# A change to a kernel

A Trainium2 kernel in raw Bass. Each change is traced through the code before it is run; then its result is given, and at the end why.

## The inputs

From the reference program:

~~~python
kernel_name = 'mk_conv_preact_d1_conv_nhwc256_868303'
_drawn_inputs = setup_inputs
def setup_inputs(seed: int = 0):
    np.random.seed(seed)
    _w = jnp.asarray
    def _rec_inputs():
        import jax
        import jax.numpy as jnp
        _gk = jax.random.key(seed)
        x = 7.22e-05 + 1 * jax.random.normal(jax.random.fold_in(_gk, 1), (32, 32, 32, 256), jnp.float32)
        return x
    x = _rec_inputs()
    def _L0_conv_setup():
        import jax, jax.numpy as jnp
        import numpy as np
        C = 256
        key = jax.random.key(seed)
        ks = jax.random.split(key, 9)
        B, H, W = (32, 32, 32)
        s = C ** (-0.5)
        inputs = jax.random.normal(ks[0], (B, H, W, C), jnp.float32)
        Wq = jax.random.normal(ks[1], (C, C), jnp.float32) * s
        Wk = jax.random.normal(ks[2], (C, C), jnp.float32) * s
        Wv = jax.random.normal(ks[3], (C, C), jnp.float32) * s
        Wo = jax.random.normal(ks[4], (C, C), jnp.float32) * s
        bq = jnp.zeros((C,), jnp.float32)
        bk = jnp.zeros((C,), jnp.float32)
        bv = jnp.zeros((C,), jnp.float32)
        bo = jnp.zeros((C,), jnp.float32)
        return {'inputs': inputs, 'Wq': Wq, 'bq': bq, 'Wk': Wk, 'bk': bk, 'Wv': Wv, 'bv': bv, 'Wo': Wo, 'bo': bo}
    _L0_conv_all = _L0_conv_setup()
    _L0_conv_in = {k: v for k, v in _L0_conv_all.items() if k in ('Wq', 'bq', 'Wk', 'bk', 'Wv', 'bv', 'Wo', 'bo', )}
    del _L0_conv_all
    return {
        "x": x,
        "L0_conv_Wq": _L0_conv_in["Wq"],
        "L0_conv_bq": _L0_conv_in["bq"],
        "L0_conv_Wk": _L0_conv_in["Wk"],
        "L0_conv_bk": _L0_conv_in["bk"],
        "L0_conv_Wv": _L0_conv_in["Wv"],
        "L0_conv_bv": _L0_conv_in["bv"],
        "L0_conv_Wo": _L0_conv_in["Wo"],
        "L0_conv_bo": _L0_conv_in["bo"],
    }
def setup_inputs(seed=0):
    import zlib
    import numpy as np
    out = dict(_drawn_inputs(seed))
    spreads = {'L0_conv_bq': (0.0, 0.8),
     'L0_conv_bk': (0.0, 0.8),
     'L0_conv_bv': (0.0, 0.1),
     'L0_conv_bo': (0.0, 0.1)}
    factors = {}
    for name, (base, spread) in spreads.items():
        noise = np.random.default_rng([zlib.crc32(name.encode()), seed]).standard_normal(out[name].shape)
        drawn = base * np.exp(spread * noise) if base else spread * noise
        out[name] = jnp.asarray(drawn.astype(out[name].dtype))
    for name, factor in factors.items():
        out[name] = (out[name] * factor).astype(out[name].dtype)
    return out
~~~

## The kernel

This version passes the check below.

~~~python
from contextlib import ExitStack
import concourse.bass as bass
from concourse import mybir
F32 = mybir.dt.float32
F32R = mybir.dt.float32r
ALU = mybir.AluOpType
ACT = mybir.ActivationFunctionType
AX_X = mybir.AxisListType.X
P = 128
GROUPS = 32
EPS = 1e-5
def attention_kernel(nc, x, x_turned, wq, bq, wk, bk, wv, bv, wo, bo, out):
    B, H, W, C = x.shape
    N = H * W
    T = N // P
    K = C // P
    CH = 2
    Q = N // CH
    TQ = Q // P
    GC = C // GROUPS
    PIECE = 2
    NP = T // PIECE
    SQ = 32
    NQ = P // SQ
    NG = SQ // GC
    QB = Q // SQ
    SB = 4
    VC = C + 2
    SCALE = float(C) ** -0.5
    x_v = x.rearrange("b h w c -> b (h w) c").rearrange("b (p t) c -> b p t c", t=T)
    out_v = out.rearrange("b h w c -> b (h w) c").rearrange("b (p t) c -> b p t c", t=T)
    with ExitStack() as ctx:
        def sb(name, shape, dt=F32):
            return ctx.enter_context(nc.sbuf_tensor(name, shape, dt))
        def sem(name):
            return ctx.enter_context(nc.semaphore(name))
        def banks(name, n):
            return [ctx.enter_context(nc.psum_tensor(f"{name}{i}", [P, 512], F32)) for i in range(n)]
        ps_s = banks("ps_s", SB)
        ps_o = banks("ps_o", TQ)
        ps_g = [ps_o[0], ps_o[1], ps_s[2], ps_s[3]]
        ps_turn = [ps_o[0], ps_o[1], ps_s[2]]
        ps_a, ps_vo, ps_gb, ps_ob = ps_s[0], ps_s[1], ps_s[3], ps_o[3]
        ident = sb("ident", [P, P])
        ones = sb("ones", [P, P])
        minus_half = sb("minus_half", [P, NG])
        a_hi = sb("a_hi", [P, K, C], F32R)
        a_lo = sb("a_lo", [P, K, C], F32R)
        vo_hi = sb("vo_hi", [P, K, C], F32R)
        vo_lo = sb("vo_lo", [P, K, C], F32R)
        g_bias = sb("g_bias", [P, K])
        out_bias = sb("out_bias", [P, C])
        x_t = sb("x_t", [P, K, N])
        h_hi = sb("h_hi", [P, K, N], F32R)
        h_lo = sb("h_lo", [P, K, N], F32R)
        g_hi = sb("g_hi", [P, K, N], F32R)
        g_lo = sb("g_lo", [P, K, N], F32R)
        v_hi = sb("v_hi", [P, T, VC], F32R)
        v_lo = sb("v_lo", [P, T, C], F32R)
        bn_parts = sb("bn_parts", [P, K, 2, 6])
        chan = sb("chan", [P, 2, SQ])
        chan_turned = sb("chan_turned", [P, 2, SQ])
        mean_sum = sb("mean_sum", [P, NG])
        dev = sb("dev", [P, NG, GC])
        dev2 = sb("dev2", [P, NG, GC])
        spread = sb("spread", [P, NG, GC])
        var_sum = sb("var_sum", [P, NG])
        g_var = sb("g_var", [P, NG])
        group_stats = sb("group_stats", [P, 2, NG])
        norm = sb("norm", [P, 2, SQ])
        s_buf = [sb(f"s_buf{c}", [P, T, Q]) for c in range(CH)]
        p_hi = [sb(f"p_hi{c}", [P, T, Q], F32R) for c in range(CH)]
        p_lo = [sb(f"p_lo{c}", [P, T, Q], F32R) for c in range(CH)]
        top2 = sb("top2", [P, 2, Q])
        top_turned = sb("top_turned", [P, Q])
        part_max = sb("part_max", [P, QB])
        parts = sb("parts", [SQ, NQ, QB])
        query_max = sb("query_max", [P, QB])
        row_max = sb("row_max", [P, Q])
        rden = sb("rden", [P, T])
        o_buf = [sb(f"o_buf{c}", [P, TQ, C]) for c in range(CH)]
        raw = s_buf[1][:, 0:4, :].rearrange("p w (k n) -> p w k n", k=K)
        turned = s_buf[1][:, 4:7, :].rearrange("p w (k n) -> p w k n", k=K)
        tail = s_buf[1][:, 7, :]
        bq_col, bv_col = tail[:, 0:K], tail[:, K:2 * K]
        bo_row = tail[0:1, 8:8 + C]
        bv_wide = o_buf[1][:, 0, 0:K * P].rearrange("p (k n) -> p k n", k=K)
        wqk_in = sem("wqk_in")
        wvo_in = sem("wvo_in")
        const_step = sem("const_step")
        w_turned_ps = sem("w_turned_ps")
        w_turned = sem("w_turned")
        bv_ready = sem("bv_ready")
        fold_ps = sem("fold_ps")
        fold_hi = sem("fold_hi")
        fold_done = sem("fold_done")
        x_copied = [sem(f"x_copied{c}") for c in range(CH)]
        xt_landed = [sem(f"xt_landed{k}") for k in range(K)]
        bn_done = sem("bn_done")
        chan_done = sem("chan_done")
        chan_turned_done = sem("chan_turned_done")
        mean_step = sem("mean_step")
        spread_step = sem("spread_step")
        var_done = sem("var_done")
        rstd_done = sem("rstd_done")
        norm_done = sem("norm_done")
        h_done = sem("h_done")
        h_hi_done = sem("h_hi_done")
        h_lo_done = sem("h_lo_done")
        g_ps = sem("g_ps")
        g_hi_done = sem("g_hi_done")
        g_lo_done = sem("g_lo_done")
        v_ps = sem("v_ps")
        v_hi_done = sem("v_hi_done")
        v_lo_done = sem("v_lo_done")
        s_ps = sem("s_ps")
        s_out = sem("s_out")
        top_step = sem("top_step")
        top_turned_done = sem("top_turned_done")
        part_max_done = sem("part_max_done")
        parts_gathered = sem("parts_gathered")
        query_max_done = sem("query_max_done")
        row_max_done = sem("row_max_done")
        diff_done = sem("diff_done")
        p_hi_done = sem("p_hi_done")
        p_done = sem("p_done")
        p_lo_done = sem("p_lo_done")
        o_ps = sem("o_ps")
        rden_done = sem("rden_done")
        o_out = sem("o_out")
        stored = [sem(f"stored{c}") for c in range(CH)]
        block = ctx.enter_context(nc.Block())
        def after(eng, semaphore, value):
            if not isinstance(value, int) or value > 0:
                eng.wait_ge(semaphore, value)
        def nothing(*_):
            pass
        def images(eng, body):
            body(0, True, False)
            with eng.Fori(1, B - 1) as b:
                body(b, False, False)
            body(B - 1, False, True)
        @block.sync
        def _(sp):
            def load_turned(b):
                after(sp, h_lo_done, b * 2)
                for k in range(K):
                    sp.dma_start(x_t[:, k, :], x_turned[b, k * P:(k + 1) * P, :]).then_inc(xt_landed[k], 16)
            def residual(b, c):
                after(sp, x_copied[c], b * 16)
                sp.dma_start(out_v[b, :, c * TQ:(c + 1) * TQ, :],
                             x_v[b, :, c * TQ:(c + 1) * TQ, :]).then_inc(x_copied[c], 16)
            def load_weight(n, w, landed):
                sp.dma_start(raw[:, n, :, :], w.rearrange("(k p) n -> p k n", p=P)).then_inc(landed, 16)
            load_weight(0, wq, wqk_in)
            load_weight(1, wk, wqk_in)
            with nc.allow_non_contiguous_dma(reason="a short vector, once"):
                sp.dma_start(bq_col, bq.rearrange("(k p) -> p k", p=P)).then_inc(wqk_in, 16)
            load_turned(0)
            load_weight(2, wv, wvo_in)
            load_weight(3, wo, wvo_in)
            with nc.allow_non_contiguous_dma(reason="a short vector, once"):
                sp.dma_start(bv_col, bv.rearrange("(k p) -> p k", p=P)).then_inc(wvo_in, 16)
            sp.dma_start(bo_row, bo.rearrange("(a n) -> a n", a=1)).then_inc(wvo_in, 16)
            residual(0, 0)
            residual(0, 1)
            def body(b, first, last):
                if not last:
                    load_turned(b + 1)
                    residual(b + 1, 0)
                    residual(b + 1, 1)
            images(sp, body)
            after(sp, x_copied[0], 16 * B)
            after(sp, x_copied[1], 16 * B)
            after(sp, stored[0], 16 * B)
            after(sp, stored[1], 16 * B)
        @block.gpsimd
        def _(pool):
            pool.memset(ident[:], 0.0).then_inc(const_step, 1)
            pool.memset(chan[:], 0.0).then_inc(const_step, 1)
            pool.memset(ones[:], 1.0).then_inc(const_step, 1)
            pool.memset(minus_half[:], -0.5).then_inc(const_step, 1)
            pool.memset(v_hi[:, :, C:C + 1].bitcast(F32), 1.0).then_inc(const_step, 1)
            pool.memset(v_hi[:, :, C + 1:VC].bitcast(F32), 0.0).then_inc(const_step, 1)
            pool.wait_ge(const_step, 6)
            pool.affine_select(out=ident[:], in_=ident[:], compare_op=ALU.not_equal, fill=1.0, base=0,
                               pattern=[[-1, P]], channel_multiplier=1).then_inc(const_step, 1)
            def store(b, c):
                after(pool, x_copied[c], b * 16 + 16)
                after(pool, o_out, b * 8 + (4 * c + 4))
                pool.dma_start(out_v[b, :, c * TQ:(c + 1) * TQ, :], o_buf[c][:],
                               accum_op=ALU.add).then_inc(stored[c], 16)
            def inverse_std(b):
                pool.wait_ge(var_done, b + 1)
                pool.tensor_tensor(group_stats[:, 1, :], g_var[:], minus_half[:], ALU.pow).then_inc(rstd_done, 1)
            inverse_std(0)
            def body(b, first, last):
                if not first:
                    store(b - 1, 1)
                if not last:
                    inverse_std(b + 1)
                store(b, 0)
            images(pool, body)
            store(B - 1, 1)
        @block.scalar
        def _(act):
            def h_parts(b):
                after(act, s_ps, b * 16)
                for k in range(K):
                    act.wait_ge(h_done, b * 2 + (k + 1))
                    nc.scalar.activation(h_hi[:, k, :], x_t[:, k, :], ACT.Copy).then_inc(h_hi_done, 1)
            def g_part(b, i):
                act.wait_ge(g_ps, b * 4 + (i + 1))
                c, k = i // 2, i % 2
                nc.scalar.activation(g_hi[:, k, c * Q:(c + 1) * Q], ps_g[i][:], ACT.Identity,
                                     bias=g_bias[:, k:k + 1]).then_inc(g_hi_done, 1)
            def v_part(b, i):
                act.wait_ge(v_ps, b * 4 + (i + 1))
                nc.scalar.activation(v_hi[:, 2 * i:2 * i + 2, 0:C], ps_g[i][:].rearrange("p (t n) -> p t n", t=2),
                                     ACT.Copy).then_inc(v_hi_done, 1)
            def scores_out(b, c, m):
                after(act, p_lo_done, b * 8 + (4 * c + m // PIECE + 1 - 8))
                act.wait_ge(s_ps, b * 16 + (8 * c + m + 1))
                nc.scalar.activation(s_buf[c][:, m, :], ps_s[(8 * c + m) % SB][:], ACT.Copy).then_inc(s_out, 1)
            def exponentials_hi(b, c, i):
                rows = slice(i * PIECE, (i + 1) * PIECE)
                if i == 0:
                    after(act, o_ps, b * 8 + (4 * c + 4 - 8))
                act.wait_ge(diff_done, b * 8 + (4 * c + i + 1))
                nc.scalar.activation(p_hi[c][:, rows, :], s_buf[c][:, rows, :], ACT.Exp,
                                     scale=SCALE).then_inc(p_hi_done, 1)
            def exponentials(b, c, i):
                piece = s_buf[c][:, i * PIECE:(i + 1) * PIECE, :]
                nc.scalar.activation(piece, piece, ACT.Exp, scale=SCALE).then_inc(p_done, 1)
            act.wait_ge(fold_ps, 1)
            nc.scalar.activation(a_hi[:], ps_a[:].rearrange("p (k n) -> p k n", k=K), ACT.Copy).then_inc(fold_hi, 1)
            h_parts(0)
            act.wait_ge(fold_ps, 3)
            nc.scalar.activation(vo_hi[:], ps_vo[:].rearrange("p (k n) -> p k n", k=K), ACT.Copy).then_inc(fold_hi, 1)
            act.wait_ge(fold_done, 2)
            for i in range(4):
                g_part(0, i)
            def softmax_beside(b, c, project):
                for i in range(NP - 1):
                    exponentials_hi(b, c, i)
                    if i == 1:
                        project(2)
                    exponentials(b, c, i)
                    if i == 0:
                        project(0)
                        project(1)
                    elif i == 1:
                        project(3)
            def last_exponentials(b, c):
                exponentials_hi(b, c, NP - 1)
                exponentials(b, c, NP - 1)
            def body(b, first, last):
                scores_out(b, 0, 0)
                if not first:
                    last_exponentials(b - 1, 1)
                for m in range(1, T):
                    scores_out(b, 0, m)
                if first:
                    for i in range(4):
                        v_part(b, i)
                softmax_beside(b, 0, nothing if first else (lambda i: v_part(b, i)))
                scores_out(b, 1, 0)
                last_exponentials(b, 0)
                for m in range(1, T):
                    scores_out(b, 1, m)
                if not last:
                    h_parts(b + 1)
                softmax_beside(b, 1, nothing if last else (lambda i: g_part(b + 1, i)))
            images(act, body)
            last_exponentials(B - 1, 1)
        @block.vector
        def _(dve):
            def channel_stats(b):
                for i in range(4):
                    h, k = i // 2, i % 2
                    if h == 0:
                        dve.wait_ge(xt_landed[k], b * 16 + 16)
                    nc.vector.bn_stats(bn_parts[:, k, h, :], x_t[:, k, h * Q:(h + 1) * Q]).then_inc(bn_done, 1)
            def channel_sums(b):
                for k in range(K):
                    nc.vector.bn_aggr(chan[:, :, k], bn_parts[:, k, :, :]).then_inc(chan_done, 1)
            def by_group(buf):
                return buf[:].unsqueeze(2).broadcast_to([P, NG, GC])
            def group_means(b):
                dve.wait_ge(chan_done, b * 2 + 2)
                nc.vector.transpose(chan_turned[:].rearrange("p s c -> p (s c)"),
                                    chan[:].rearrange("p s c -> p (s c)")).then_inc(chan_turned_done, 1)
                dve.wait_ge(chan_turned_done, b + 1)
                nc.vector.tensor_reduce(mean_sum[:], chan_turned[:, 0, :].rearrange("p (g c) -> p g c", c=GC), AX_X,
                                        ALU.add).then_inc(mean_step, 1)
            def group_spread(b):
                dve.wait_ge(mean_step, b * 2 + 1)
                nc.vector.scalar_tensor_tensor(out=dev[:], in0=by_group(mean_sum), scalar=-1.0 / GC,
                                               in1=chan_turned[:, 0, :].rearrange("p (g c) -> p g c", c=GC),
                                               op0=ALU.mult, op1=ALU.add).then_inc(spread_step, 1)
                nc.vector.tensor_scalar(group_stats[:, 0, :], mean_sum[:], 1.0 / GC, None,
                                        ALU.mult).then_inc(mean_step, 1)
                dve.wait_ge(spread_step, b * 4 + 1)
                nc.vector.tensor_tensor(dev2[:], dev[:], dev[:], ALU.mult).then_inc(spread_step, 1)
                dve.wait_ge(spread_step, b * 4 + 2)
                nc.vector.tensor_tensor(spread[:], chan_turned[:, 1, :].rearrange("p (g c) -> p g c", c=GC), dev2[:],
                                        ALU.add).then_inc(spread_step, 1)
            def group_variance(b):
                dve.wait_ge(spread_step, b * 4 + 3)
                nc.vector.tensor_reduce(var_sum[:], spread[:], AX_X, ALU.add).then_inc(spread_step, 1)
                dve.wait_ge(spread_step, b * 4 + 4)
                nc.vector.tensor_scalar(g_var[:], var_sum[:], 1.0 / GC, EPS, ALU.mult, ALU.add).then_inc(var_done, 1)
            def turn_back(b):
                dve.wait_ge(mean_step, b * 2 + 2)
                dve.wait_ge(rstd_done, b + 1)
                nc.vector.transpose(norm[:].rearrange("p s (g c) -> p (s g) c", c=GC),
                                    group_stats[:].rearrange("p s g -> p (s g)").unsqueeze(2)
                                    .broadcast_to([P, 2 * NG, GC])).then_inc(norm_done, 1)
            def normalise(b):
                dve.wait_ge(norm_done, b + 1)
                for k in range(K):
                    nc.vector.tensor_scalar(x_t[:, k, :], x_t[:, k, :], norm[:, 0, k:k + 1], norm[:, 1, k:k + 1],
                                            ALU.subtract, ALU.mult).then_inc(h_done, 1)
            def h_rest(b, k):
                dve.wait_ge(h_hi_done, b * 2 + (k + 1))
                nc.vector.tensor_tensor(h_lo[:, k, :], x_t[:, k, :], h_hi[:, k, :].bitcast(F32),
                                        ALU.subtract).then_inc(h_lo_done, 1)
            def g_rest(b, i):
                c, k = i // 2, i % 2
                cols = slice(c * Q, (c + 1) * Q)
                dve.wait_ge(g_hi_done, b * 4 + (i + 1))
                nc.vector.scalar_tensor_tensor(out=g_lo[:, k, cols], in0=ps_g[i][:], scalar=g_bias[:, k:k + 1],
                                               in1=g_hi[:, k, cols].bitcast(F32), op0=ALU.add,
                                               op1=ALU.subtract).then_inc(g_lo_done, 1)
            def v_rest(b, i):
                dve.wait_ge(v_hi_done, b * 4 + (i + 1))
                nc.vector.tensor_tensor(v_lo[:, 2 * i:2 * i + 2, :], ps_g[i][:].rearrange("p (t n) -> p t n", t=2),
                                        v_hi[:, 2 * i:2 * i + 2, 0:C].bitcast(F32), ALU.subtract).then_inc(v_lo_done, 1)
            def maxima(b, c, step):
                s, top = s_buf[c], top2[:, 0, :]
                left, right, to, tiles = ((s[:, 0:2, :], s[:, 2:4, :], top2[:], 4),
                                          (top2[:], s[:, 4:6, :], top2[:], 6),
                                          (top, top2[:, 1, :], top, 6),
                                          (top, s[:, 6, :], top, 7),
                                          (top, s[:, 7, :], top, 8))[step]
                if step:
                    dve.wait_ge(top_step, b * 10 + (5 * c + step))
                dve.wait_ge(s_out, b * 16 + (8 * c + tiles))
                nc.vector.tensor_tensor(to, left, right, ALU.max).then_inc(top_step, 1)
            def part_maxima(b, c):
                dve.wait_ge(top_step, b * 10 + (5 * c + 5))
                nc.vector.transpose(top_turned[:], top2[:, 0, :]).then_inc(top_turned_done, 1)
                dve.wait_ge(top_turned_done, b * 2 + (c + 1))
                nc.vector.tensor_reduce(part_max[:], top_turned[:].rearrange("p (i k) -> p i k", k=SQ), AX_X,
                                        ALU.max).then_inc(part_max_done, 1)
            def query_maxima(b, c):
                dve.wait_ge(part_max_done, b * 2 + (c + 1))
                for a in range(NQ):
                    nc.vector.tensor_copy(parts[:, a, :], part_max[a * SQ:(a + 1) * SQ, :]).then_inc(parts_gathered, 1)
                dve.wait_ge(parts_gathered, (b * 2 + (c + 1)) * NQ)
                for a in range(NQ):
                    nc.vector.tensor_reduce(query_max[a * SQ:(a + 1) * SQ, :], parts[:].rearrange("p a i -> p i a"),
                                            AX_X, ALU.max).then_inc(query_max_done, 1)
            def row_maxima(b, c):
                dve.wait_ge(query_max_done, (b * 2 + (c + 1)) * NQ)
                nc.vector.transpose(row_max[:].rearrange("p (i k) -> p i k", k=SQ),
                                    query_max[:].unsqueeze(2).broadcast_to([P, QB, SQ])).then_inc(row_max_done, 1)
            def difference(b, c, i):
                piece = s_buf[c][:, i * PIECE:(i + 1) * PIECE, :]
                if i == 0:
                    dve.wait_ge(row_max_done, b * 2 + (c + 1))
                nc.vector.tensor_tensor(piece, piece, row_max[:].unsqueeze(1).broadcast_to([P, PIECE, Q]),
                                        ALU.subtract).then_inc(diff_done, 1)
            def p_rest(b, c, i):
                rows = slice(i * PIECE, (i + 1) * PIECE)
                if i == 0:
                    after(dve, o_ps, b * 8 + (4 * c + 4 - 8))
                dve.wait_ge(p_done, b * 8 + (4 * c + i + 1))
                nc.vector.tensor_tensor(p_lo[c][:, rows, :], s_buf[c][:, rows, :], p_hi[c][:, rows, :].bitcast(F32),
                                        ALU.subtract).then_inc(p_lo_done, 1)
            def finish(b, c, j):
                t = c * TQ + j
                dve.wait_ge(o_ps, b * 8 + (4 * c + j + 1))
                nc.vector.reciprocal(rden[:, t:t + 1], ps_o[j][:, C:C + 1]).then_inc(rden_done, 1)
                if j == 0:
                    dve.wait_ge(fold_done, 4)
                    after(dve, stored[c], b * 16)
                dve.wait_ge(rden_done, b * 8 + (4 * c + j + 1))
                nc.vector.scalar_tensor_tensor(out=o_buf[c][:, j, :], in0=ps_o[j][:, 0:C], scalar=rden[:, t:t + 1],
                                               in1=out_bias[:], op0=ALU.mult, op1=ALU.add).then_inc(o_out, 1)
            def turned_out(n):
                dve.wait_ge(w_turned_ps, n + 1)
                nc.vector.tensor_copy(turned[:, n, :, :],
                                      ps_turn[n][:].rearrange("p (k n) -> p k n", k=K)).then_inc(w_turned, 1)
            def fold_rest(n, hi, lo, ps):
                dve.wait_ge(fold_hi, n + 1)
                nc.vector.tensor_tensor(lo[:], ps[:].rearrange("p (k n) -> p k n", k=K),
                                        hi[:].bitcast(F32), ALU.subtract).then_inc(fold_done, 1)
            turned_out(0)
            turned_out(1)
            channel_stats(0)
            dve.wait_ge(const_step, 7)
            dve.wait_ge(bn_done, 4)
            channel_sums(0)
            fold_rest(0, a_hi, a_lo, ps_a)
            dve.wait_ge(fold_ps, 2)
            nc.vector.tensor_copy(g_bias[:], ps_gb[:, 0:K]).then_inc(fold_done, 1)
            group_means(0)
            group_spread(0)
            group_variance(0)
            turned_out(2)
            dve.wait_ge(wvo_in, 16 * 4)
            dve.wait_ge(const_step, 7)
            for j in range(K):
                nc.vector.tensor_scalar(bv_wide[:, j, :], ones[:], bv_col[:, j:j + 1], None, ALU.mult).then_inc(bv_ready, 1)
            turn_back(0)
            normalise(0)
            for k in range(K):
                h_rest(0, k)
            fold_rest(1, vo_hi, vo_lo, ps_vo)
            dve.wait_ge(fold_ps, 4)
            nc.vector.tensor_copy(out_bias[:], ps_ob[:, 0:C]).then_inc(fold_done, 1)
            for i in range(4):
                g_rest(0, i)
            def softmax_beside(b, c, finish_tile, h_next, project, next_stats, next_sums):
                part_maxima(b, c)
                finish_tile(0)
                query_maxima(b, c)
                finish_tile(1)
                row_maxima(b, c)
                h_next(0)
                h_next(1)
                difference(b, c, 0)
                difference(b, c, 1)
                finish_tile(2)
                difference(b, c, 2)
                next_stats()
                project(0)
                next_sums()
                finish_tile(3)
                project(1)
                p_rest(b, c, 0)
                project(2)
                difference(b, c, 3)
                project(3)
                p_rest(b, c, 1)
                p_rest(b, c, 2)
                p_rest(b, c, 3)
            def body(b, first, last):
                def next_stats():
                    channel_stats(b + 1)
                    dve.wait_ge(bn_done, b * 4 + 8)
                for step in range(5):
                    maxima(b, 0, step)
                if first:
                    next_stats()
                    for i in range(4):
                        v_rest(b, i)
                    channel_sums(b + 1)
                    softmax_beside(b, 0, nothing, nothing, nothing, nothing, nothing)
                elif last:
                    softmax_beside(b, 0, lambda j: finish(b - 1, 1, j), nothing, lambda i: v_rest(b, i),
                                   nothing, nothing)
                else:
                    softmax_beside(b, 0, lambda j: finish(b - 1, 1, j), nothing, lambda i: v_rest(b, i),
                                   next_stats, lambda: channel_sums(b + 1))
                if not last:
                    group_means(b + 1)
                    group_spread(b + 1)
                maxima(b, 1, 0)
                if not last:
                    group_variance(b + 1)
                maxima(b, 1, 1)
                if not last:
                    turn_back(b + 1)
                maxima(b, 1, 2)
                if not last:
                    normalise(b + 1)
                maxima(b, 1, 3)
                maxima(b, 1, 4)
                softmax_beside(b, 1, lambda j: finish(b, 0, j), nothing if last else (lambda k: h_rest(b + 1, k)),
                               nothing if last else (lambda i: g_rest(b + 1, i)), nothing, nothing)
            images(dve, body)
            for j in range(TQ):
                finish(B - 1, 1, j)
        @block.tensor
        def _(pe):
            def product(ps, pairs, sem_done, start=True, stop=True):
                for n, (stationary, moving) in enumerate(pairs):
                    last = nc.tensor.matmul(ps, stationary, moving, start=start and n == 0,
                                            stop=stop and n == len(pairs) - 1)
                if sem_done is not None:
                    last.then_inc(sem_done, 1)
            wq_t, wk_t, wv_t = (turned[:, n, :, :] for n in range(3))
            wo_sb = raw[:, 3, :, :]
            def turn_weight(n):
                for j in range(K):
                    for k in range(K):
                        last = nc.tensor.transpose(ps_turn[n][:, j * C + k * P:j * C + (k + 1) * P],
                                                   raw[:, n, k, j * P:(j + 1) * P], ident[:])
                last.then_inc(w_turned_ps, 1)
            def fold(ps, left_t, right):
                for k in range(K):
                    product(ps[:, k * C:(k + 1) * C],
                            [(left_t[:, j, k * P:(k + 1) * P], right[:, j, :]) for j in range(K)],
                            fold_ps if k == K - 1 else None)
            def project_g(b):
                pe.wait_ge(h_hi_done, b * 2 + 2)
                pe.wait_ge(h_lo_done, b * 2 + 2)
                for i in range(4):
                    c, k = i // 2, i % 2
                    if i < 2:
                        after(pe, o_out, b * 8 + (i + 1 - 8))
                    elif i == 2:
                        after(pe, s_out, b * 16)
                    rows, cols = slice(k * P, (k + 1) * P), slice(c * Q, (c + 1) * Q)
                    product(ps_g[i][:], [(a[:, kk, rows], h[:, kk, cols]) for kk in range(K)
                                             for a, h in ((a_hi, h_hi), (a_hi, h_lo), (a_lo, h_hi))], g_ps)
            def project_v(b):
                for i in range(4):
                    if i < 2:
                        after(pe, o_out, b * 8 + (i + 1 - 4))
                    elif i == 2:
                        pe.wait_ge(s_out, b * 16 + 8)
                    for tt in range(2):
                        cols = slice((2 * i + tt) * P, (2 * i + tt + 1) * P)
                        product(ps_g[i][:, tt * C:(tt + 1) * C],
                                [(h[:, kk, cols], w[:, kk, :]) for kk in range(K)
                                 for h, w in ((h_hi, vo_hi), (h_hi, vo_lo), (h_lo, vo_hi))],
                                v_ps if tt == 1 else None)
            def scores(b, c, m):
                if m == 0:
                    pe.wait_ge(g_lo_done, b * 4 + (2 * c + 2))
                if m in (2, 3):
                    pe.wait_ge(v_lo_done if c else g_lo_done, b * 4 + (m + 1))
                after(pe, s_out, b * 16 + (8 * c + m + 1 - SB))
                rows, cols = slice(m * P, (m + 1) * P), slice(c * Q, (c + 1) * Q)
                product(ps_s[(8 * c + m) % SB][:], [(h[:, kk, rows], g[:, kk, cols]) for kk in range(K)
                                                    for h, g in ((h_hi, g_hi), (h_hi, g_lo), (h_lo, g_hi))], s_ps)
            def attend(b, c, j):
                if j == 0:
                    pe.wait_ge(v_lo_done, b * 4 + 4)
                if j >= 2:
                    after(pe, o_out, b * 8 + (4 * c + j + 1 - 4))
                ps, cols = ps_o[j], slice(j * P, (j + 1) * P)
                for m in range(T):
                    if j == 0 and m % PIECE == 0:
                        pe.wait_ge(p_lo_done, b * 8 + (4 * c + m // PIECE + 1))
                    nc.tensor.matmul(ps[:, 0:VC], p_hi[c][:, m, cols], v_hi[:, m, :], start=m == 0, stop=False)
                    nc.tensor.matmul(ps[:, 0:C], p_hi[c][:, m, cols], v_lo[:, m, :], start=False, stop=False)
                    last = nc.tensor.matmul(ps[:, 0:VC], p_lo[c][:, m, cols], v_hi[:, m, :], start=False,
                                            stop=m == T - 1)
                last.then_inc(o_ps, 1)
            pe.wait_ge(wqk_in, 16 * 3)
            pe.wait_ge(const_step, 7)
            turn_weight(0)
            turn_weight(1)
            pe.wait_ge(w_turned, 2)
            fold(ps_a, wq_t, wk_t)
            for k in range(K):
                product(ps_gb[:, k:k + 1], [(wk_t[:, j, k * P:(k + 1) * P], bq_col[:, j:j + 1]) for j in range(K)],
                        fold_ps if k == K - 1 else None)
            pe.wait_ge(wvo_in, 16 * 4)
            turn_weight(2)
            pe.wait_ge(w_turned, 3)
            fold(ps_vo, wv_t, wo_sb)
            pe.wait_ge(bv_ready, K)
            product(ps_ob[:, 0:C], [(bv_wide[:, j, :], wo_sb[:, j, :]) for j in range(K)]
                    + [(ones[0:1, :], bo_row)], fold_ps)
            pe.wait_ge(fold_done, 2)
            project_g(0)
            pe.wait_ge(fold_done, 4)
            def body(b, first, last):
                for m in range(T):
                    scores(b, 0, m)
                if not first:
                    for j in range(TQ):
                        attend(b - 1, 1, j)
                project_v(b)
                for m in range(T):
                    scores(b, 1, m)
                for j in range(TQ):
                    attend(b, 0, j)
                if not last:
                    project_g(b + 1)
            images(pe, body)
            for j in range(TQ):
                attend(B - 1, 1, j)
_INS = ['x'] + [f'L0_conv_{n}' for n in ('Wq', 'bq', 'Wk', 'bk', 'Wv', 'bv', 'Wo', 'bo')]
_OUTS = [((32, 32, 32, 256), 'float32')]
def kernel(**inputs):
    import numpy as _np
    import concourse.bacc as _bacc
    from concourse import mybir as _mybir
    from concourse.bass_utils import run_bass_kernel_spmd as _run
    nc = _bacc.Bacc("TRN2", target_bir_lowering=False, num_devices=1)
    arrays, args = {}, []
    for name in _INS:
        a = _np.ascontiguousarray(inputs[name])
        arrays[f"in_{name}_dram"] = a
        args.append(nc.dram_tensor(f"in_{name}_dram", a.shape, _mybir.dt.from_np(a.dtype), kind="ExternalInput").ap())
    for i, (shape, dtype) in enumerate(_OUTS):
        dt = _mybir.dt.from_np(_np.dtype(dtype))
        args.append(nc.dram_tensor(f"out_{i}_dram", shape, dt, kind="ExternalOutput").ap())
    B, H, W, C = arrays["in_x_dram"].shape
    x_turned = arrays["in_x_dram"].reshape(B, P, H * W // P, C).transpose(0, 3, 2, 1).reshape(B, C, H * W)
    arrays["in_x_turned_dram"] = _np.ascontiguousarray(x_turned)
    turned = nc.dram_tensor("in_x_turned_dram", x_turned.shape, _mybir.dt.float32, kind="ExternalInput").ap()
    attention_kernel(nc, args[0], turned, *args[1:])
    r = _run(nc, [arrays], core_ids=[0])
    got = tuple(r.results[0][f"out_{i}_dram"] for i in range(len(_OUTS)))
    return got[0]
~~~

## The check

Each version is built for the chip and then run in the instruction-level simulator with its race detector on. The run must end, and the outputs must be finite and agree with the reference within bounds. A version can fail by a data race, a semaphore race, a deadlock, NaN or inf, wrong values, a read of memory that it has not written, or a refusal by the build. The simulator fills memory that was never written with NaN and refuses most reads of bytes that still belong to an earlier tile.

## Change 1, to the kernel above

~~~diff
--- before.py
+++ after.py
@@ -40,7 +40,7 @@
         ps_o = banks("ps_o", TQ)
         ps_g = [ps_o[0], ps_o[1], ps_s[2], ps_s[3]]
         ps_turn = [ps_o[0], ps_o[1], ps_s[2]]
-        ps_a, ps_vo, ps_gb, ps_ob = ps_s[0], ps_s[1], ps_s[3], ps_o[3]
+        ps_a, ps_vo, ps_gb, ps_ob, ps_idle = ps_s[0], ps_s[1], ps_s[3], ps_o[3], ps_o[2]
         ident = sb("ident", [P, P])
         ones = sb("ones", [P, P])
         minus_half = sb("minus_half", [P, NG])
@@ -86,6 +86,7 @@
         bo_row = tail[0:1, 8:8 + C]
         bv_wide = o_buf[1][:, 0, 0:K * P].rearrange("p (k n) -> p k n", k=K)
         wqk_in = sem("wqk_in")
+        bq_in = sem("bq_in")
         wvo_in = sem("wvo_in")
         const_step = sem("const_step")
         w_turned_ps = sem("w_turned_ps")
@@ -104,6 +105,9 @@
         var_done = sem("var_done")
         rstd_done = sem("rstd_done")
         norm_done = sem("norm_done")
+        first_h = sem("first_h")
+        first_h_hi = sem("first_h_hi")
+        first_h_lo = sem("first_h_lo")
         h_done = sem("h_done")
         h_hi_done = sem("h_hi_done")
         h_lo_done = sem("h_lo_done")
@@ -152,14 +156,13 @@
                              x_v[b, :, c * TQ:(c + 1) * TQ, :]).then_inc(x_copied[c], 16)
             def load_weight(n, w, landed):
                 sp.dma_start(raw[:, n, :, :], w.rearrange("(k p) n -> p k n", p=P)).then_inc(landed, 16)
+            load_turned(0)
             load_weight(0, wq, wqk_in)
             load_weight(1, wk, wqk_in)
-            with nc.allow_non_contiguous_dma(reason="a short vector, once"):
-                sp.dma_start(bq_col, bq.rearrange("(k p) -> p k", p=P)).then_inc(wqk_in, 16)
-            load_turned(0)
             load_weight(2, wv, wvo_in)
             load_weight(3, wo, wvo_in)
-            with nc.allow_non_contiguous_dma(reason="a short vector, once"):
+            with nc.allow_non_contiguous_dma(reason="two short vectors, once"):
+                sp.dma_start(bq_col, bq.rearrange("(k p) -> p k", p=P)).then_inc(bq_in, 16)
                 sp.dma_start(bv_col, bv.rearrange("(k p) -> p k", p=P)).then_inc(wvo_in, 16)
             sp.dma_start(bo_row, bo.rearrange("(a n) -> a n", a=1)).then_inc(wvo_in, 16)
             residual(0, 0)
@@ -205,10 +208,14 @@
         @block.scalar
         def _(act):
             def h_parts(b):
-                after(act, s_ps, b * 16)
+                act.wait_ge(s_ps, b * 16)
                 for k in range(K):
                     act.wait_ge(h_done, b * 2 + (k + 1))
                     nc.scalar.activation(h_hi[:, k, :], x_t[:, k, :], ACT.Copy).then_inc(h_hi_done, 1)
+            def first_h_part(k, c, ready, done):
+                act.wait_ge(ready, k + 1)
+                cols = slice(c * Q, (c + 1) * Q)
+                nc.scalar.activation(h_hi[:, k, cols], x_t[:, k, cols], ACT.Copy).then_inc(done, 1)
             def g_part(b, i):
                 act.wait_ge(g_ps, b * 4 + (i + 1))
                 c, k = i // 2, i % 2
@@ -232,11 +239,22 @@
             def exponentials(b, c, i):
                 piece = s_buf[c][:, i * PIECE:(i + 1) * PIECE, :]
                 nc.scalar.activation(piece, piece, ACT.Exp, scale=SCALE).then_inc(p_done, 1)
-            act.wait_ge(fold_ps, 1)
-            nc.scalar.activation(a_hi[:], ps_a[:].rearrange("p (k n) -> p k n", k=K), ACT.Copy).then_inc(fold_hi, 1)
-            h_parts(0)
-            act.wait_ge(fold_ps, 3)
-            nc.scalar.activation(vo_hi[:], ps_vo[:].rearrange("p (k n) -> p k n", k=K), ACT.Copy).then_inc(fold_hi, 1)
+            def turned_out(n):
+                act.wait_ge(w_turned_ps, n + 1)
+                nc.scalar.activation(turned[:, n, :, :], ps_turn[n][:].rearrange("p (k n) -> p k n", k=K),
+                                     ACT.Copy).then_inc(w_turned, 1)
+            def fold_first(hi, ps, value):
+                act.wait_ge(fold_ps, value)
+                nc.scalar.activation(hi[:], ps[:].rearrange("p (k n) -> p k n", k=K), ACT.Copy).then_inc(fold_hi, 1)
+            turned_out(0)
+            turned_out(1)
+            turned_out(2)
+            first_h_part(0, 0, first_h, first_h_hi)
+            first_h_part(1, 0, first_h, first_h_hi)
+            fold_first(a_hi, ps_a, 1)
+            first_h_part(0, 1, h_done, h_hi_done)
+            first_h_part(1, 1, h_done, h_hi_done)
+            fold_first(vo_hi, ps_vo, 3)
             act.wait_ge(fold_done, 2)
             for i in range(4):
                 g_part(0, i)
@@ -254,6 +272,22 @@
             def last_exponentials(b, c):
                 exponentials_hi(b, c, NP - 1)
                 exponentials(b, c, NP - 1)
+            def first_softmax():
+                for i in range(4):
+                    v_part(0, i)
+                exponentials_hi(0, 0, 0)
+                scores_out(0, 1, 0)
+                exponentials(0, 0, 0)
+                scores_out(0, 1, 1)
+                exponentials_hi(0, 0, 1)
+                scores_out(0, 1, 2)
+                exponentials(0, 0, 1)
+                scores_out(0, 1, 3)
+                for i in (2, 3):
+                    exponentials_hi(0, 0, i)
+                    exponentials(0, 0, i)
+                for m in range(4, T):
+                    scores_out(0, 1, m)
             def body(b, first, last):
                 scores_out(b, 0, 0)
                 if not first:
@@ -261,13 +295,13 @@
                 for m in range(1, T):
                     scores_out(b, 0, m)
                 if first:
-                    for i in range(4):
-                        v_part(b, i)
-                softmax_beside(b, 0, nothing if first else (lambda i: v_part(b, i)))
-                scores_out(b, 1, 0)
-                last_exponentials(b, 0)
-                for m in range(1, T):
-                    scores_out(b, 1, m)
+                    first_softmax()
+                else:
+                    softmax_beside(b, 0, lambda i: v_part(b, i))
+                    scores_out(b, 1, 0)
+                    last_exponentials(b, 0)
+                    for m in range(1, T):
+                        scores_out(b, 1, m)
                 if not last:
                     h_parts(b + 1)
                 softmax_beside(b, 1, nothing if last else (lambda i: g_part(b + 1, i)))
@@ -321,6 +355,15 @@
                 for k in range(K):
                     nc.vector.tensor_scalar(x_t[:, k, :], x_t[:, k, :], norm[:, 0, k:k + 1], norm[:, 1, k:k + 1],
                                             ALU.subtract, ALU.mult).then_inc(h_done, 1)
+            def first_normalise(k, c, done):
+                cols = slice(c * Q, (c + 1) * Q)
+                nc.vector.tensor_scalar(x_t[:, k, cols], x_t[:, k, cols], norm[:, 0, k:k + 1], norm[:, 1, k:k + 1],
+                                        ALU.subtract, ALU.mult).then_inc(done, 1)
+            def first_h_rest(k, c, ready, done):
+                cols = slice(c * Q, (c + 1) * Q)
+                dve.wait_ge(ready, k + 1)
+                nc.vector.tensor_tensor(h_lo[:, k, cols], x_t[:, k, cols], h_hi[:, k, cols].bitcast(F32),
+                                        ALU.subtract).then_inc(done, 1)
             def h_rest(b, k):
                 dve.wait_ge(h_hi_done, b * 2 + (k + 1))
                 nc.vector.tensor_tensor(h_lo[:, k, :], x_t[:, k, :], h_hi[:, k, :].bitcast(F32),
@@ -388,40 +431,66 @@
                 dve.wait_ge(rden_done, b * 8 + (4 * c + j + 1))
                 nc.vector.scalar_tensor_tensor(out=o_buf[c][:, j, :], in0=ps_o[j][:, 0:C], scalar=rden[:, t:t + 1],
                                                in1=out_bias[:], op0=ALU.mult, op1=ALU.add).then_inc(o_out, 1)
-            def turned_out(n):
-                dve.wait_ge(w_turned_ps, n + 1)
-                nc.vector.tensor_copy(turned[:, n, :, :],
-                                      ps_turn[n][:].rearrange("p (k n) -> p k n", k=K)).then_inc(w_turned, 1)
             def fold_rest(n, hi, lo, ps):
                 dve.wait_ge(fold_hi, n + 1)
                 nc.vector.tensor_tensor(lo[:], ps[:].rearrange("p (k n) -> p k n", k=K),
                                         hi[:].bitcast(F32), ALU.subtract).then_inc(fold_done, 1)
-            turned_out(0)
-            turned_out(1)
             channel_stats(0)
             dve.wait_ge(const_step, 7)
             dve.wait_ge(bn_done, 4)
             channel_sums(0)
-            fold_rest(0, a_hi, a_lo, ps_a)
-            dve.wait_ge(fold_ps, 2)
-            nc.vector.tensor_copy(g_bias[:], ps_gb[:, 0:K]).then_inc(fold_done, 1)
             group_means(0)
             group_spread(0)
             group_variance(0)
-            turned_out(2)
             dve.wait_ge(wvo_in, 16 * 4)
-            dve.wait_ge(const_step, 7)
             for j in range(K):
                 nc.vector.tensor_scalar(bv_wide[:, j, :], ones[:], bv_col[:, j:j + 1], None, ALU.mult).then_inc(bv_ready, 1)
             turn_back(0)
-            normalise(0)
-            for k in range(K):
-                h_rest(0, k)
+            dve.wait_ge(norm_done, 1)
+            first_normalise(0, 0, first_h)
+            first_normalise(1, 0, first_h)
+            first_normalise(0, 1, h_done)
+            first_normalise(1, 1, h_done)
+            first_h_rest(0, 0, first_h_hi, first_h_lo)
+            first_h_rest(1, 0, first_h_hi, first_h_lo)
+            fold_rest(0, a_hi, a_lo, ps_a)
+            first_h_rest(0, 1, h_hi_done, h_lo_done)
+            first_h_rest(1, 1, h_hi_done, h_lo_done)
+            dve.wait_ge(fold_ps, 2)
+            nc.vector.tensor_copy(g_bias[:], ps_gb[:, 0:K]).then_inc(fold_done, 1)
             fold_rest(1, vo_hi, vo_lo, ps_vo)
             dve.wait_ge(fold_ps, 4)
             nc.vector.tensor_copy(out_bias[:], ps_ob[:, 0:C]).then_inc(fold_done, 1)
             for i in range(4):
                 g_rest(0, i)
+            def second_stats():
+                channel_stats(1)
+                dve.wait_ge(bn_done, 8)
+                channel_sums(1)
+                group_means(1)
+                group_spread(1)
+                maxima(0, 0, 0)
+                group_variance(1)
+                maxima(0, 0, 1)
+                turn_back(1)
+                maxima(0, 0, 2)
+                normalise(1)
+                maxima(0, 0, 3)
+                maxima(0, 0, 4)
+            def first_softmax():
+                part_maxima(0, 0)
+                query_maxima(0, 0)
+                row_maxima(0, 0)
+                difference(0, 0, 0)
+                for i in range(4):
+                    v_rest(0, i)
+                difference(0, 0, 1)
+                p_rest(0, 0, 0)
+                difference(0, 0, 2)
+                p_rest(0, 0, 1)
+                difference(0, 0, 3)
+                p_rest(0, 0, 2)
+                p_rest(0, 0, 3)
             def softmax_beside(b, c, finish_tile, h_next, project, next_stats, next_sums):
                 part_maxima(b, c)
                 finish_tile(0)
@@ -450,31 +519,29 @@
                 def next_stats():
                     channel_stats(b + 1)
                     dve.wait_ge(bn_done, b * 4 + 8)
-                for step in range(5):
-                    maxima(b, 0, step)
                 if first:
-                    next_stats()
-                    for i in range(4):
-                        v_rest(b, i)
-                    channel_sums(b + 1)
-                    softmax_beside(b, 0, nothing, nothing, nothing, nothing, nothing)
-                elif last:
+                    second_stats()
+                    first_softmax()
+                else:
+                    for step in range(5):
+                        maxima(b, 0, step)
+                if last:
                     softmax_beside(b, 0, lambda j: finish(b - 1, 1, j), nothing, lambda i: v_rest(b, i),
                                    nothing, nothing)
-                else:
+                elif not first:
                     softmax_beside(b, 0, lambda j: finish(b - 1, 1, j), nothing, lambda i: v_rest(b, i),
                                    next_stats, lambda: channel_sums(b + 1))
-                if not last:
+                if not first and not last:
                     group_means(b + 1)
                     group_spread(b + 1)
                 maxima(b, 1, 0)
-                if not last:
+                if not first and not last:
                     group_variance(b + 1)
                 maxima(b, 1, 1)
-                if not last:
+                if not first and not last:
                     turn_back(b + 1)
                 maxima(b, 1, 2)
-                if not last:
+                if not first and not last:
                     normalise(b + 1)
                 maxima(b, 1, 3)
                 maxima(b, 1, 4)
@@ -504,11 +571,18 @@
                     product(ps[:, k * C:(k + 1) * C],
                             [(left_t[:, j, k * P:(k + 1) * P], right[:, j, :]) for j in range(K)],
                             fold_ps if k == K - 1 else None)
-            def project_g(b):
-                pe.wait_ge(h_hi_done, b * 2 + 2)
-                pe.wait_ge(h_lo_done, b * 2 + 2)
+            def project_g(b, first=False):
+                if first:
+                    pe.wait_ge(first_h_hi, 2)
+                    pe.wait_ge(first_h_lo, 2)
+                else:
+                    pe.wait_ge(h_hi_done, b * 2 + 2)
+                    pe.wait_ge(h_lo_done, b * 2 + 2)
                 for i in range(4):
                     c, k = i // 2, i % 2
+                    if first and i == 2:
+                        pe.wait_ge(h_hi_done, 2)
+                        pe.wait_ge(h_lo_done, 2)
                     if i < 2:
                         after(pe, o_out, b * 8 + (i + 1 - 8))
                     elif i == 2:
@@ -551,24 +625,27 @@
                     last = nc.tensor.matmul(ps[:, 0:VC], p_lo[c][:, m, cols], v_hi[:, m, :], start=False,
                                             stop=m == T - 1)
                 last.then_inc(o_ps, 1)
-            pe.wait_ge(wqk_in, 16 * 3)
             pe.wait_ge(const_step, 7)
+            for _ in range(22):
+                nc.tensor.matmul(ps_idle[:, 0:P], ident[:], ones[:], start=True, stop=True)
+            pe.wait_ge(wqk_in, 16 * 2)
             turn_weight(0)
             turn_weight(1)
+            pe.wait_ge(wvo_in, 16 * 2)
+            turn_weight(2)
             pe.wait_ge(w_turned, 2)
             fold(ps_a, wq_t, wk_t)
+            pe.wait_ge(bq_in, 16)
             for k in range(K):
                 product(ps_gb[:, k:k + 1], [(wk_t[:, j, k * P:(k + 1) * P], bq_col[:, j:j + 1]) for j in range(K)],
                         fold_ps if k == K - 1 else None)
-            pe.wait_ge(wvo_in, 16 * 4)
-            turn_weight(2)
             pe.wait_ge(w_turned, 3)
             fold(ps_vo, wv_t, wo_sb)
             pe.wait_ge(bv_ready, K)
             product(ps_ob[:, 0:C], [(bv_wide[:, j, :], wo_sb[:, j, :]) for j in range(K)]
                     + [(ones[0:1, :], bo_row)], fold_ps)
             pe.wait_ge(fold_done, 2)
-            project_g(0)
+            project_g(0, True)
             pe.wait_ge(fold_done, 4)
             def body(b, first, last):
                 for m in range(T):
~~~

### Trace

1. Hunks in order.
 - `ps_idle` names `ps_o[2]`. New semaphores are `bq_in`, `first_h`, `first_h_hi` and `first_h_lo`.
 - SP: `load_turned(0)` goes first. `bq_col` moves from `wqk_in` to `bq_in`. `wvo_in` keeps wv, wo, bv and bo.
 - ACT: takes over `turned_out`, splits image 0's h by column halves, and gets `first_softmax`.
 - DVE: half-wise normalise and rest, `second_stats`, `first_softmax`, new conditions in `body`.
 - PE: `project_g(b, first)`, 22 idle matmuls, waits `wqk_in` 32, `wvo_in` 32 and `bq_in` 16, and `turn_weight(2)` earlier.

2. Idle matmuls. They read `ident` and `ones` after `const_step` 7 and write `ps_o[2]` columns 0..127 with `start=True`. No one reads them. The first later user of that bank is `attend(0,0,2)`, on the same engine, whose first matmul starts a fresh group over columns 0:VC. TensorE matmuls run in program order. Closed.

3. `wqk_in` and `bq_in`. `wqk_in` now has two DMAs, total 32, and PE waits `16 * 2`, the full sum. `bq_in` has one DMA, and PE waits 16 before the products with `bq_col`. Both waits can only be met by everything landing.

4. `wvo_in`. SP issues, with no wait between them, `load_weight(2, wv, wvo_in)`, `load_weight(3, wo, wvo_in)`, then `bv_col` `.then_inc(wvo_in, 16)` and `bo_row` `.then_inc(wvo_in, 16)`. The total is 64. DVE still waits `16 * 4`. PE now runs `pe.wait_ge(wvo_in, 16 * 2)` before `turn_weight(2)`. Can 32 be reached without wv and wo both landed? The four DMAs are in flight together. The Trainium skill's page on DMA says that completion is not FIFO per issuing engine, that an HWDGE copy using k engines has 16 − k posted at once, and that two DMAs in flight on one semaphore let a later one fill the count. `bo_row` is one row and `bv_col` a short vector, so their 32 increments may arrive first, or mix with partial counts from the 256 KiB weights. So 32 is a value that different sets of increments can meet.

5. What follows from that wait. `turn_weight(2)` reads `raw[:, 2, ...]`, and `fold(ps_vo, wv_t, wo_sb)` reads `raw[:, 3, ...]`, after `bq_in` 16, whose DMA SP issues behind wo, and `w_turned` 3. Neither has a full-count wait on `wvo_in` in front: the only 64 wait is on DVE, reaching PE through `bv_ready` after the fold. Thus the wv read is also not strictly ordered with its DMA writes. `bo_row` is read later, after `bv_ready`, which follows DVE's 64, so that read is covered.

6. Turned weights on ACT. `turn_weight(n)` writes `ps_o[0]`, `ps_o[1]`, `ps_s[2]`, and ACT copies each after `w_turned_ps` n+1. PE folds at `w_turned` 2 and 3. ACT reading one bank while PE writes another is no conflict, since the three differ. `project_g(0)` reuses all three after the fold at `w_turned` 3. Closed.

7. Image 0 halves. DVE: `first_normalise` gives `first_h` 1, 2 and `h_done` 1, 2. ACT waits `ready` k+1 for each part and increments `first_h_hi` 1, 2 and `h_hi_done` 1, 2. DVE's `first_h_rest` uses the same values to `first_h_lo` and `h_lo_done`. Image 1 waits `h_done` 3, 4, so the counts per image stay at 2. `project_g` with `first` waits for the left halves (columns 0:Q, i = 0, 1) and for `h_hi_done`, `h_lo_done` 2 at i = 2. Column ranges match c = i // 2.
 May `load_turned(1)` overwrite x_t early? It waits `h_lo_done` 2, from the last `first_h_rest`, issued behind the left halves on the strict FIFO of VectorE. ACT's reads come before through `first_h_hi` and `h_hi_done`. Closed.

8. Fold order. DVE: `fold_rest(0)` makes `fold_done` 1, `g_bias` 2, `fold_rest(1)` 3, `out_bias` 4. PE waits 2 before `project_g`, so `ps_gb` = `ps_s[3]` is free for i = 3; ACT waits 2 before `g_part`. `a_lo` is 1. PE reaches `fold_ps` 1..4 before that: `fold_ps` 4 needs `bv_ready`, given by DVE before `turn_back(0)`. ACT's `fold_first(a_hi, ps_a, 1)` stands behind `first_h` parts, which need only DVE's normalise. No cycle.

9. Softmax of image 0. DVE's `second_stats` needs `xt_landed` 32, whose DMA waits on `h_lo_done` 2; pool runs `inverse_std(1)` first in its body. `maxima` need `s_out` 4..8 from ACT's scores. ACT then runs `v_part(0, 0..3)`; PE's `project_v(0)` needs `s_out` 8. `exponentials_hi(0,0,0)` needs `diff_done` 1, issued before `v_rest`. `scores_out(0,1,2)` needs `s_ps` 11, whose score waits `v_lo_done` 3: `v_rest` 0..3 follow diff 0 and wait only on `v_hi_done`. `exponentials_hi(0,0,1)` needs diff 2, behind `v_rest`. `p_rest(0,0,0)` needs `p_done` 1, which ACT gives before score copy 1. `scores_out(0,1,4..7)` come after all exponentials of c = 0, and DVE asks for `s_out` 12 only after them. No deadlock.

10. `s_buf[1]` alias. ACT's first write there is `scores_out(0,1,0)` at `s_ps` 9, after PE finished with `raw`, `turned` and `tail`. DVE's `bv_col` read precedes via `bv_ready`. Closed.

11. Body flags at b = 1: DVE runs five maxima, then `softmax_beside` with next stats, and `group_means(2)` under `not first and not last`. With first, `last` is false and `elif not first` skips. Image counts of `mean_step`, `spread_step` and `top_step` continue unbroken.

12. Weighing. Deadlock, space and values close. The fault is the PE wait for 32 on a semaphore that four concurrent DMAs bring to 64. The ambiguous wait exists on every schedule and is met at that wait, before the resulting unordered reads of `raw[:, 2]`. The forecast is a semaphore race, with a data race on those reads as the second possibility.

Verdict before the run: it fails with a semaphore race (chance of passing: 6 in 100).

### Result

The version failed with a semaphore race.

~~~text
SemaphoreRace: PE (I-1270) waits for semaphore $102 wvo_in >= 32, which can be met by SP (I-56) (incremented it to 16), SP (I-57) (incremented it to 32) and also by SP (I-59) (incremented it to 48), SP (I-60) (incremented it to 64): on hardware the wait may pass after either.
~~~

## Trying a fix

Step 4 found this: PE's `wvo_in >= 32` can be met by SP's I-56 and I-57 (to 16, 32), likely the weights, or by I-59 and I-60 (to 48, 64), likely `bv_col` and `bo_row`. The weights and vectors need separate counts.

~~~diff
--- before.py
+++ after.py
@@ -89,4 +89,5 @@
         bq_in = sem("bq_in")
         wvo_in = sem("wvo_in")
+        bvo_in = sem("bvo_in")
         const_step = sem("const_step")
         w_turned_ps = sem("w_turned_ps")
@@ -164,6 +165,6 @@
             with nc.allow_non_contiguous_dma(reason="two short vectors, once"):
                 sp.dma_start(bq_col, bq.rearrange("(k p) -> p k", p=P)).then_inc(bq_in, 16)
-                sp.dma_start(bv_col, bv.rearrange("(k p) -> p k", p=P)).then_inc(wvo_in, 16)
-            sp.dma_start(bo_row, bo.rearrange("(a n) -> a n", a=1)).then_inc(wvo_in, 16)
+                sp.dma_start(bv_col, bv.rearrange("(k p) -> p k", p=P)).then_inc(bvo_in, 16)
+            sp.dma_start(bo_row, bo.rearrange("(a n) -> a n", a=1)).then_inc(bvo_in, 16)
             residual(0, 0)
             residual(0, 1)
@@ -443,5 +444,5 @@
             group_spread(0)
             group_variance(0)
-            dve.wait_ge(wvo_in, 16 * 4)
+            dve.wait_ge(bvo_in, 16 * 2)
             for j in range(K):
                 nc.vector.tensor_scalar(bv_wide[:, j, :], ones[:], bv_col[:, j:j + 1], None, ALU.mult).then_inc(bv_ready, 1)
~~~

Both weights now bring `wvo_in` to exactly 32, and both vectors bring `bvo_in` to exactly 32, so each wait needs every increment. PE's wait covers wv and wo; DVE's covers `bv_col` and, through `bv_ready`, `bo_row`. One semaphore is added and no buffer. The remaining risk is a hidden fault in the reordered image 0 work; its counts close on recount, so a pass is likely. Chance of passing: 88 in 100.

The patched version passed the check.

The run confirms that with the two vectors on `bvo_in` neither wait for 32 is ambiguous, and that no other fault shows in the simulator; the patched version was not run on a chip. The patch cures the fault. PE keeps its early wait for the two weights, and DVE, which reads neither weight, waits for the vectors alone, so nothing of the change is given up. No other place needs mending.

## Why change 1 failed

The message names the wait and the two pairs of increments that can meet it. The deciding rule is on the Trainium skill's page on DMA: completion is not FIFO per issuing engine, so with several unordered DMAs in flight on one semaphore only the full sum of their increments shows that a given one of them has landed. The passing kernel had that sum on PE, `pe.wait_ge(wvo_in, 16 * 4)` before `turn_weight(2)`. By that page a chip could be harmed by the lowered wait: PE may transpose wv weights that have not landed. That was not run.

The trace in hindsight. Step 4 decided it and holds. The second fault in steps 5 and 12, the reads of `raw[:, 2]` before its DMA is known to have landed, follows from the same wait. The patched version does not have it, because its 32 is the full count of the two weight loads. The pass also settles, for the simulator, the deadlock questions of steps 8 and 9 and the alias of step 10: of the lines they rest on, the patch changes only the semaphore of the two vector loads, and the semaphore and count of DVE's wait before `bv_ready`. One statement of step 10 is false, though its conclusion stands: `scores_out(0,1,0)` is not ACT's first write to `s_buf[1]`, since ACT's `turned_out` now writes `turned`, which is a part of it. It is ACT's first write of scores there.

To carry over. When a change lowers a wait on a semaphore that several unordered DMAs increment, check each increment that the new value does not count. It is safe if it is ordered after the wait, or after the increments that the wait counts; if it is ordered after neither, the count does not tell which DMA landed.
